# Placement of two batch-0 gate/up units around the last attention group in a statically ordered, hand-synchronised decoder-layer kernel

A Trainium2 kernel in raw Bass, reviewed for correctness before it was run.

## The reference

~~~python
import numpy as np
import jax
import jax.numpy as jnp
def _softmax(x, axis=-1):
    return jax.nn.softmax(x, axis=axis)
def _gelu(x):
    return jax.nn.gelu(x, approximate=True)
def _silu(x):
    return jax.nn.silu(x)
def _sigmoid(x):
    return jax.nn.sigmoid(x)
def _layernorm(x, axis=-1, eps=1e-05):
    m = jnp.mean(x, axis=axis, keepdims=True)
    v = jnp.var(x, axis=axis, keepdims=True)
    return (x - m) / jnp.sqrt(v + eps)
def _scatter_add(tgt, idx, src, axis=0):
    return tgt.at[idx].add(src)
def _segment_sum(src, seg, n):
    return jax.ops.segment_sum(src, seg, n)
kernel_name = 'mk_decoder_postln_d1_seqx_r4_4ed880'
def setup_inputs(seed: int=0):
    np.random.seed(seed)
    _w = jnp.asarray
    def _rec_inputs():
        import jax
        import jax.numpy as jnp
        _rk = jax.random.key(seed)
        x = 0.0001212 + 1 * jax.random.normal(jax.random.fold_in(_rk, 1), (4, 512, 512), jnp.float32)
        _lenS = 512 - jax.random.randint(jax.random.fold_in(_rk, 7), (4,), 0, max(1, 512 // 4) + 1, jnp.int32)
        _lenS2 = 512 - jax.random.randint(jax.random.fold_in(_rk, 8), (4,), 0, max(1, 512 // 4) + 1, jnp.int32)
        _ctx_2048P = jax.random.normal(jax.random.fold_in(_rk, 11), (4, 16, 512), jnp.float32)
        _ctx_2048c = jax.random.dirichlet(jax.random.fold_in(_rk, 511), 0.3 * jnp.ones((16,), jnp.float32), (4, 512))
        _ctx_2048t = jnp.einsum('bsk,bkd->bsd', _ctx_2048c, _ctx_2048P)
        _ctx_2048t = _ctx_2048t * jax.lax.rsqrt(jnp.mean(jnp.square(_ctx_2048t)) + 1e-12) * 0.953939
        ctx_2048 = 0.000173663 + 1.0001 * (_ctx_2048t + 0.3 * jax.random.normal(jax.random.fold_in(_rk, 611), (4, 512, 512), jnp.float32))
        return (x, ctx_2048)
    x, ctx_2048 = _rec_inputs()
    def _L0_attn_setup():
        import jax, jax.numpy as jnp
        import numpy as np
        import math
        HIDDEN = 512
        NUM_HEADS = 16
        HEAD_SIZE = HIDDEN // NUM_HEADS
        BATCH = 2
        SEQ = 512
        key = jax.random.key(seed)
        k_x, k_wq, k_bq, k_wo, k_bo = jax.random.split(key, 5)
        scale_in = 1.0 / math.sqrt(HIDDEN)
        return {'x': jax.random.normal(k_x, (BATCH, SEQ, HIDDEN), dtype=jnp.float32), 'Wqkv': jax.random.normal(k_wq, (HIDDEN, 3 * HIDDEN), dtype=jnp.float32) * scale_in, 'bqkv': jax.random.normal(k_bq, (3 * HIDDEN,), dtype=jnp.float32) * 0.01, 'Wo': jax.random.normal(k_wo, (HIDDEN, HIDDEN), dtype=jnp.float32) * scale_in, 'bo': jax.random.normal(k_bo, (HIDDEN,), dtype=jnp.float32) * 0.01}
    _L0_attn_all = _L0_attn_setup()
    _L0_attn_in = {k: v for k, v in _L0_attn_all.items() if k in ('Wqkv', 'bqkv', 'Wo', 'bo')}
    del _L0_attn_all
    def _L0_xattn_setup():
        import jax, jax.numpy as jnp
        import numpy as np
        B_DIM, T_DIM, C_DIM = (16, 256, 512)
        def _wkv(w, u, k, v):
            Bn, Tn, Cn = k.shape
            NEG_INF = jnp.float32(-1e+38)
            def step(carry, kv_t):
                p, q, o = carry
                kt, vt = kv_t
                no = jnp.maximum(o, u + kt)
                A = jnp.exp(o - no)
                E = jnp.exp(u + kt - no)
                y = (A * p + E * vt) / (A * q + E)
                no2 = jnp.maximum(w + o, kt)
                A2 = jnp.exp(w + o - no2)
                E2 = jnp.exp(kt - no2)
                return ((A2 * p + E2 * vt, A2 * q + E2, no2), y)
            init = (jnp.zeros((Bn, Cn), k.dtype), jnp.zeros((Bn, Cn), k.dtype), jnp.full((Bn, Cn), NEG_INF, k.dtype))
            kT = jnp.moveaxis(k, 1, 0)
            vT = jnp.moveaxis(v, 1, 0)
            _, yT = jax.lax.scan(step, init, (kT, vT))
            return jnp.moveaxis(yT, 0, 1)
        key = jax.random.key(seed)
        k1, k2, k3, k4 = jax.random.split(key, 4)
        w = -jnp.exp(jax.random.normal(k1, (C_DIM,), jnp.float32))
        u = jax.random.normal(k2, (C_DIM,), jnp.float32)
        k = jax.random.normal(k3, (B_DIM, T_DIM, C_DIM), jnp.float32)
        v = jax.random.normal(k4, (B_DIM, T_DIM, C_DIM), jnp.float32)
        return {'B': B_DIM, 'T': T_DIM, 'C': C_DIM, 'w': w, 'u': u, 'k': k, 'v': v}
    _L0_xattn_all = _L0_xattn_setup()
    _L0_xattn_in = {k: v for k, v in _L0_xattn_all.items() if k in ('w', 'u')}
    del _L0_xattn_all
    def _L0_ffn_setup():
        import jax, jax.numpy as jnp
        import numpy as np
        ZERO_POINT = 128.0
        def _dequant(wq, scale):
            return (wq.astype(jnp.float32) - ZERO_POINT) * scale[:, None]
        key = jax.random.key(seed)
        ks = jax.random.split(key, 7)
        H, I = (512, 2048)
        B, S = (2, 512)
        hidden_state = jax.random.normal(ks[0], (B, S, H), dtype=jnp.float32)
        gate_w = jax.random.randint(ks[1], (I, H), 0, 64, dtype=jnp.int32)
        up_w = jax.random.randint(ks[2], (I, H), 0, 64, dtype=jnp.int32)
        down_w = jax.random.randint(ks[3], (H, I), 0, 64, dtype=jnp.int32)
        gate_scale = jax.random.uniform(ks[4], (I,), dtype=jnp.float32) * 0.02
        up_scale = jax.random.uniform(ks[5], (I,), dtype=jnp.float32) * 0.02
        down_scale = jax.random.uniform(ks[6], (H,), dtype=jnp.float32) * 0.02
        return {'hidden_state': hidden_state, 'gate_w': gate_w, 'gate_scale': gate_scale, 'up_w': up_w, 'up_scale': up_scale, 'down_w': down_w, 'down_scale': down_scale}
    _L0_ffn_all = _L0_ffn_setup()
    _L0_ffn_in = {k: v for k, v in _L0_ffn_all.items() if k in ('gate_w', 'gate_scale', 'up_w', 'up_scale', 'down_w', 'down_scale')}
    del _L0_ffn_all
    return {'x': x, 'ctx_2048': ctx_2048, 'L0_attn_Wqkv': _L0_attn_in['Wqkv'], 'L0_attn_bqkv': _L0_attn_in['bqkv'], 'L0_attn_Wo': _L0_attn_in['Wo'], 'L0_attn_bo': _L0_attn_in['bo'], 'L0_xattn_w': _L0_xattn_in['w'], 'L0_xattn_u': _L0_xattn_in['u'], 'L0_ffn_gate_w': _L0_ffn_in['gate_w'], 'L0_ffn_gate_scale': _L0_ffn_in['gate_scale'], 'L0_ffn_up_w': _L0_ffn_in['up_w'], 'L0_ffn_up_scale': _L0_ffn_in['up_scale'], 'L0_ffn_down_w': _L0_ffn_in['down_w'], 'L0_ffn_down_scale': _L0_ffn_in['down_scale']}
def reference(x, ctx_2048, L0_attn_Wqkv, L0_attn_bqkv, L0_attn_Wo, L0_attn_bo, L0_xattn_w, L0_xattn_u, L0_ffn_gate_w, L0_ffn_gate_scale, L0_ffn_up_w, L0_ffn_up_scale, L0_ffn_down_w, L0_ffn_down_scale):
    import jax
    import jax.numpy as jnp
    def _L0_attn_ref(x, Wqkv, bqkv, Wo, bo):
        import jax, jax.numpy as jnp
        import numpy as np
        import math
        HIDDEN = 512
        NUM_HEADS = 16
        HEAD_SIZE = HIDDEN // NUM_HEADS
        BATCH = 2
        SEQ = 512
        b, s, _ = x.shape
        kqv = x @ Wqkv + bqkv
        kqv = kqv.reshape(b, s, 3, NUM_HEADS, HEAD_SIZE)
        q = kqv[:, :, 0]
        k = kqv[:, :, 1]
        v = kqv[:, :, 2]
        scores = jnp.einsum('bsnh,btnh->bnst', k, q) / math.sqrt(HEAD_SIZE)
        ones = jnp.ones_like(scores)
        scores = jnp.triu(scores) + -10000.0 * jnp.tril(ones, k=-1)
        attn = jax.nn.softmax(scores, axis=2)
        out = jnp.einsum('bnkq,bknh->bqnh', attn, v)
        out = out.reshape(b, s, NUM_HEADS * HEAD_SIZE)
        return out @ Wo + bo
    def _L0_xattn_ref(B, T, C, w, u, k, v):
        import jax, jax.numpy as jnp
        import numpy as np
        B_DIM, T_DIM, C_DIM = (16, 256, 512)
        def _wkv(w, u, k, v):
            Bn, Tn, Cn = k.shape
            NEG_INF = jnp.float32(-1e+38)
            def step(carry, kv_t):
                p, q, o = carry
                kt, vt = kv_t
                no = jnp.maximum(o, u + kt)
                A = jnp.exp(o - no)
                E = jnp.exp(u + kt - no)
                y = (A * p + E * vt) / (A * q + E)
                no2 = jnp.maximum(w + o, kt)
                A2 = jnp.exp(w + o - no2)
                E2 = jnp.exp(kt - no2)
                return ((A2 * p + E2 * vt, A2 * q + E2, no2), y)
            init = (jnp.zeros((Bn, Cn), k.dtype), jnp.zeros((Bn, Cn), k.dtype), jnp.full((Bn, Cn), NEG_INF, k.dtype))
            kT = jnp.moveaxis(k, 1, 0)
            vT = jnp.moveaxis(v, 1, 0)
            _, yT = jax.lax.scan(step, init, (kT, vT))
            return jnp.moveaxis(yT, 0, 1)
        return _wkv(w, u, k, v)
    def _L0_ffn_ref(hidden_state, gate_w, gate_scale, up_w, up_scale, down_w, down_scale):
        import jax, jax.numpy as jnp
        import numpy as np
        ZERO_POINT = 128.0
        def _dequant(wq, scale):
            return (wq.astype(jnp.float32) - ZERO_POINT) * scale[:, None]
        Wg = _dequant(gate_w, gate_scale)
        Wu = _dequant(up_w, up_scale)
        Wd = _dequant(down_w, down_scale)
        g = jnp.einsum('bsh,ih->bsi', hidden_state, Wg)
        u = jnp.einsum('bsh,ih->bsi', hidden_state, Wu)
        h = jax.nn.silu(g) * u
        return jnp.einsum('bsi,hi->bsh', h, Wd)
    x = _layernorm(x + _L0_attn_ref(x, L0_attn_Wqkv, L0_attn_bqkv, L0_attn_Wo, L0_attn_bo), axis=-1)
    x = _layernorm(x + _L0_xattn_ref(4, 512, 512, L0_xattn_w, L0_xattn_u, x, ctx_2048), axis=-1)
    x = _layernorm(x + _L0_ffn_ref(x, L0_ffn_gate_w, L0_ffn_gate_scale, L0_ffn_up_w, L0_ffn_up_scale, L0_ffn_down_w, L0_ffn_down_scale), axis=-1)
    return x
_drawn_inputs = setup_inputs
def setup_inputs(seed=0):
    import zlib
    import numpy as np
    out = dict(_drawn_inputs(seed))
    spreads = {}
    factors = {'L0_attn_bqkv': 3.601, 'L0_attn_bo': 2.924}
    for name, (base, spread) in spreads.items():
        noise = np.random.default_rng([zlib.crc32(name.encode()), seed]).standard_normal(out[name].shape)
        drawn = base * np.exp(spread * noise) if base else spread * noise
        out[name] = jnp.asarray(drawn.astype(out[name].dtype))
    for name, factor in factors.items():
        out[name] = (out[name] * factor).astype(out[name].dtype)
    return out
~~~

## The kernel before

This version passed the check below.

Parts that the change does not touch are left out, as marked.

~~~python
from contextlib import ExitStack
import concourse.bass as bass
from concourse import mybir
ALU = mybir.AluOpType
ACT = mybir.ActivationFunctionType
F32 = mybir.dt.float32
F16 = mybir.dt.float16
BF16 = mybir.dt.bfloat16
B, S, D, NH, HD, I = 4, 512, 512, 16, 32, 2048
P = 128
T = S // P
NG = B * T
NHG = 4 * NG
IT = I // P
WS = 64.0
SC = 1.0 / (float(HD) ** 0.5 * WS * WS)
EPS = 1e-5
EOFF = {0: 0, 1: 128, 2: 384, 3: 768}
ALL = (0, 1, 2, 3, 4, 5, 6, 7)
TRI = ((2,), (1, 3), (0,))
TOFF = {0: 0, 1: 512, 3: 896, 2: 1024}
TBASE = {0: 1024, 1: 512, 2: 0}
CHUNKS = ((0, 128), (512, 640), (1024, 1536), (128, 512), (640, 1024))
SBANK, TBANK, GBANK = (0, 1, 2), (3, 4), (5, 6, 7)
CONSTS = ("ident", "mask", "cnt", "clip", "lt", "bv")
CONSTS2 = ("bo", "wc", "uc", "gs", "us")
PVS = 2
WKV_AT = {(0, 0): (6, 6), (0, 1): (6, 14), (0, 2): (7, 6), (0, 3): (7, 13), (1, 0): (13, 4), (1, 1): (14, 4), (1, 2): (15, 2)}
WKV_IN = {(1, 3): (0, 6), (2, 0): (0, 16), (2, 1): (0, 18), (2, 2): (1, 2), (2, 3): (1, 6), (3, 0): (1, 16),
          (3, 1): (1, 18), (3, 2): (2, 2), (3, 3): (2, 6)}
YT_IN, X2_IN, WO_IN, ZERO_IN = (10, 11, 12, 13), (16, 16, 17, 17), (6, 7, 8, 9), 7
COPIES_ON_DVE = (0, 1, 2, 3, 4, 5, 8, 9, 10, 11, 12)
VCUT, WCUT, WCUT2 = 12, 3, 12
QOFF, V0, V1, U0, U1, U2, W0, W1, W2, W3 = 11, 2, 11, 3, 4, 13, 3, 12, 0, 6
EARLY, E0, YTS, ZPS, WOS, X2S, ZGS = 4, 9, 2, 2, 4, 6, 2
XLOAD, XSPLIT = (14, 15, 18, 19), (1, 2, 5, 6)
NSLOT, SP2, HOLD = (3, 1, 1, 1), 3, 11
# ... lines 38 to 70 left out
def early(b, it):
    return b == 0 and it < EARLY
def on_dve(H, item):
    return item == 0 and H // 4 in COPIES_ON_DVE
EMPTIED = {
# ... lines 76 to 91 left out
def timetable():
# ... lines 93 to 148 left out
        add("weigh", H, i)
        late(2, lambda: add("exp", H, i))
    def turn(H, item):
        tt.unit("turn", H, item, pool=TBANK[n_turn[0] % 2:][:1])
        n_turn[0] += 1
        add("turn", H, item)
        late(0, lambda: add("et2" if on_dve(H, item) else "et", H, item))
    def spread(n, which):
        tt.unit("spread", n, which)
        add("spread", n, which)
        if which == 0:
            late(1, lambda: add("eb", n))
    def normed(n, hold):
        def first():
            add("t1", n)
            add("t2", n)
        tt.unfinished.discard(("pv", n))
        late(2, first)
        return lambda: (late(1, lambda: add("t3", n)), late(1 + hold, lambda: add("oh", n)),
                        late(4 + hold, lambda: add("ol", n)))
    def wkv(b, c):
        def ek():
            if b or c:
                tt.flush(("divide", *divmod(T * b + c - 1, T), T - 1))
            add("ek", b, c)
        tt.flush(("norm", 0, b, 0, T))
        tt.unit("x1t", b, c)
        add("x1t", b, c)
        late(1, ek)
        late(2, lambda: add("scan_q", b, c))
        late(3, lambda: add("scan_p", b, c))
        for k in range(T):
            late(4 + k, lambda k=k: add("divide", b, c, k))
    def yt(b, t):
        def residual():
            add("r2", b, t)
            if t == T - 1:
                add("rstd", 1, b, 0, T)
                late(1, lambda: add("norm", 1, b, 0, T))
                if b + 1 < B:
                    add("load_ct", b + 1)
        tt.flush(("divide", b, T - 1, T - 1))
        tt.unit("yt", b, t)
        add("yt", b, t)
        late(3, residual)
    def x2t(b, c):
        tt.flush(("norm", 1, b, 0, T))
        tt.unit("x2t", b, c)
        add("x2t", b, c)
        add("x2h", b, c)
        add("x2l", b, c)
    def gu_parts(b, it, pools):
        def part(p):
            name = "gate" if p < 2 else "up"
            if p % 2 == 0:
                tt.unit(name, b, it, pool=pools[p // 2])
                tt.unfinished.add((name, b, it))
            add(name, b, it, p % 2)
            if p % 2:
                tt.unfinished.discard((name, b, it))
            if p == 1:
                add("th", b, it)
                if early(b, it):
                    add("aa", b, it)
            if p == 3:
                add("hf", b, it)
                add("hh", b, it)
                add("hl", b, it)
        return [lambda p=p: part(p) for p in range(4)]
    def gu(b, it):
        for u in gu_parts(b, it, (ALL, ALL)):
            u()
    def y(b, t):
        tt.unit("y", b, t)
        add("y", b, t)
        add("yd", b, t)
        add("r3", b, t)
        add("rstd", 2, b, t, t + 1)
        late(1, lambda: last(b, t))
    def last(b, t):
        add("norm", 2, b, t, t + 1)
        add("out", b, t)
    add("loads")
    add("split_x", 0, 0)
    add("split_w", 0)
    for k in (1, 2, 3):
        add("split_x", 0, k)
    add("split_w", 1)
    add("scale_bqk")
    add("split_w", 2)
    for u in qk_units(0):
        u()
    tick()
    tick()
    add("split_w", 3)
    add("split_w", 4)
    for u in v_units(0):
        u()
        tick()
    for i in (3, 2, 1, 0):
        score(0, i)
        weigh(0, i)
        tick()
    extra = {}
    def at(n, slot, *piece):
        extra.setdefault((n, slot), []).append(piece)
    at(1, 1, "load_second")
    at(1, 6, "small")
    at(2, WOS, "split_wo")
    for k in range(T):
        at(3, 3, "load_f", "wu", k)
    for b in range(B):
        at(b + 1, 3, "load_rest", b)
        at(b + 3, 8, "add_bo", b)
    for k in range(T):
        at(7, 4 * k + ZPS, "zero", "wu", k)
    for piece, place in WKV_AT.items():
        at(*place, "wkv", *piece)
    for t in range(T):
        at(8, YTS + (14 - YTS) * t // 3, "yt", 0, t)
    for b in range(B - 1):
        for k in range(T):
            at(4 * b + 1 + XLOAD[k] // 16, XLOAD[k] % 16, "load_x", b + 1, k)
            at(4 * b + 2, XSPLIT[k], "split_x", b + 1, k)
    for k in range(T):
        at(NG - 2, X2S, "load_f", "wg", k)
        at(NG - 2, X2S + 3 * k, "x2t", 0, k)
        at(NG - 1, ZGS + 2 * k, "zero", "wg", k)
    at(8, 0, "load_ds")
    calls = {"wkv": wkv, "yt": yt, "x2t": x2t}
    slot_turn = ((1, 2), None, (0, 0), (0, 1))
    rest = {}
    def finish(n, slot):
        g = (n + 1) % T
        s0 = NSLOT[g]
        if slot == s0:
            tt.unit("sv", n)
            add("sv", n)
            spread(n, 0)
            rest[n] = normed(n, HOLD if g == 1 and n >= T else 0)
        if slot == s0 + SP2:
            spread(n, 1)
            rest[n]()
    for n in range(NG):
        b, g = divmod(n, T)
        qs = qk_units(n + 2) if n + 2 < NG else []
        if n == 0:
            todo = [(qk_units(1), 0, 6), (qs, 9, 16)]
        elif g == T - 1:
            vs = v_units(b + 1) if b + 1 < B else []
            todo = [(vs[:VCUT], V0, V1), (qs, V1, 16)]
            if b == B - 1:
                todo = [([u for it in range(EARLY) for u in gu_parts(0, it, (GBANK, GBANK))], E0, 16)]
        elif b == B - 1:
            wos = wo_units(b - 1) if g == 0 else wos
            todo = ([(qs, 4, 10), (wos[:6], 10, 16)], [(wos[6:], 3, 11), (qs, 11, 16)], [])[g]
        elif g == 0:
            wos = wo_units(b - 1)
            todo = [(qs, U1, U2), (wos[:WCUT], U2, 16)]
        elif g == 1 and b:
            todo = [(wos[WCUT:WCUT2], W0, W1), (qs, W1, 16)]
        elif g == 2 and b:
            todo = [(wos[WCUT2:], W2, W3), (qs, QOFF, 16)]
        else:
            todo = [(qs, QOFF, 16)]
        per = [[] for _ in range(16)]
        for units, s0, s1 in todo:
            for k, u in enumerate(units):
                per[s0 + k * (s1 - s0) // len(units)].append(u)
        for slot in range(16):
            h, k = divmod(slot, 4)
            H = 4 * n + h
            tick()
            if H + 1 < NHG:
                score(H + 1, 3 - k)
            if n and slot == PVS:
                tt.unit("pv", n - 1)
                tt.unfinished.add(("pv", n - 1))
                add("pv", n - 1)
            if slot_turn[k] and H >= slot_turn[k][0]:
                turn(H - slot_turn[k][0], slot_turn[k][1])
            if H + 1 < NHG:
                weigh(H + 1, 3 - k)
            if n:
                finish(n - 1, slot)
            for u in per[slot]:
                u()
            for what, *a in extra.get((n, slot), ()):
                if what in calls:
                    calls[what](*a)
                else:
                    add(what, *a)
                    if what == "split_wo":
                        add("load_ct", 0)
        add("emx", n)
        late(1, lambda n=n: add("expand", n))
    tt.pool = ALL
    for k in range(T):
        add("load_f", "wd", k)
    turn(NHG - 1, 2)
    tt.unit("pv", NG - 1)
    add("pv", NG - 1)
    spread(NG - 1, 0)
    tt.unit("sv", NG - 1)
    add("sv", NG - 1)
    rest[NG - 1] = normed(NG - 1, 0)
    tick()
    spread(NG - 1, 1)
    rest[NG - 1]()
    tick()
    wo3 = wo_units(B - 1)
    beside = {}
    for piece, place in WKV_IN.items():
        beside.setdefault(place, []).append(lambda piece=piece: wkv(*piece))
    for t in range(T):
        beside.setdefault((0, WO_IN[t]), []).extend(wo3[3 * t:3 * t + 3])
        for b in range(1, B):
            beside.setdefault((b - 1, YT_IN[t]), []).append(lambda b=b, t=t: yt(b, t))
            beside.setdefault((b - 1, X2_IN[t]), []).append(lambda b=b, t=t: x2t(b, t))
    for b in range(B):
        for it in range(0 if b else EARLY, IT):
            gu(b, it)
            tick()
            if b == 0 and 0 <= it - ZERO_IN < IT // 2:
                add("zero", "wd", 2 * (it - ZERO_IN))
                add("zero", "wd", 2 * (it - ZERO_IN) + 1)
            for u in beside.get((b, it), ()):
                u()
            tick()
        for t in range(T):
            y(b, t)
            for u in beside.get((b, IT + t), ()):
                u()
            for _ in range(4):
                tick()
    tt.flush()
    return tt
class Waiting:
    def __init__(self, e):
        self.e, self.had = e, {}
    def wait_ge(self, sem, value):
        if self.had.get(id(sem), 0) < value:
            self.had[id(sem)] = value
            self.e.wait_ge(sem, value)
def decoder_layer(nc, xT, x, ctxT, wqkv, bqk, bv, wo, bo, wcol, ucol, gateT, gsc, upT, usc, downT, dsc,
                  cmask, ccnt, clt, out):
    with ExitStack() as ctx:
        build(nc, ctx, xT, x, ctxT, wqkv, bqk, bv, wo, bo, wcol, ucol, gateT, gsc, upT, usc, downT, dsc,
              cmask, ccnt, clt, out)
def build(nc, ctx, xT, x, ctxT, wqkv, bqk, bv, wo, bo, wcol, ucol, gateT, gsc, upT, usc, downT, dsc,
          cmask, ccnt, clt, out):
    def sb(stack, name, shape, dt):
        return stack.enter_context(nc.sbuf_tensor(name, shape, dt))
    wu = sb(ctx, "wu", [P, T, I], F16)
    woh, wol = sb(ctx, "woh", [P, T, D], F16), sb(ctx, "wol", [P, T, D], F16)
    X = [sb(ctx, f"x{b}", [P, T, D], F32) for b in range(B)]
    CT = sb(ctx, "ct", [P, T, S], F32)
    EK, EKV = (sb(ctx, n, [P, S], F32) for n in ("ek", "ekv"))
    EK2S = [sb(ctx, f"ek2_{k}", [P, S], F32) for k in (0, 1)]
    G2, C2 = (sb(ctx, n, [P, IT], F32) for n in ("g2", "c2"))
    PS, QS_ = sb(ctx, "ps", [P, S + 1], F32), sb(ctx, "qs_", [P, S + 1], F32)
    MASK, IDENT = sb(ctx, "mask", [P, S], F32), sb(ctx, "ident", [P, P], F32)
    LT = sb(ctx, "lt", [P, P + 16], F32)
    SUF = sb(ctx, "suf", [P, B, 16], F32)
    CNT, CLIP = sb(ctx, "cnt", [P, 16], F32), sb(ctx, "clip", [P, T], F32)
    BO = sb(ctx, "bo", [P, D], F32)
    DS = BO
    BQK, BV = sb(ctx, "bqk", [P, 8], F32), sb(ctx, "bv", [P, T], F32)
    WC, UC = sb(ctx, "wc", [P, T], F32), sb(ctx, "uc", [P, T], F32)
    EW, NMU, MU2 = sb(ctx, "ew", [P, T], F32), sb(ctx, "nmu", [P, T], F32), sb(ctx, "mu2", [P, T], F32)
    GS, US, GT, CC = (sb(ctx, n, [P, IT], F32) for n in ("gs", "us", "gt", "cc"))
    NT, HALF = sb(ctx, "nt", [P, 1], F32), sb(ctx, "half", [P, T], F32)
    NM, DEN, EM, D2 = (sb(ctx, n, [P, 4, 16], F32) for n in ("nm", "den", "em", "d2"))
    ST, MV = sb(ctx, "st", [P, 12, T, 6], F32), sb(ctx, "mv", [P, 12, T, 2], F32)
    VE, RS = sb(ctx, "ve", [P, 12, T], F32), sb(ctx, "rs", [P, 12, T], F32)
    with ExitStack() as a:
        wqh, wql = sb(a, "wqh", [P, T, 3 * D], F16), sb(a, "wql", [P, T, 3 * D], F16)
        QS, KS = sb(a, "qs", [P, 2, 4, S], F16), sb(a, "ks", [P, 2, 4, S], F16)
        XT = sb(a, "xt", [P, 2, S], F32)
        xh, xl = sb(a, "xh", [P, T, S], F16), sb(a, "xl", [P, T, S], F16)
        HILO = {"q": sb(a, "qhl", [P, 2, S], F16), "k": sb(a, "khl", [P, 2, S], F16)}
        VV = sb(a, "v", [P, 2, T, D], F32)
        EE = sb(a, "ee", [P, 7 * 1280], F32)
        RX, EX, EB = (sb(a, n, [P, S], F32) for n in ("rx", "ex", "eb"))
        oh, ol = sb(a, "oh", [P, T, S], F16), sb(a, "ol", [P, T, S], F16)
    with ExitStack() as f:
        wg = sb(f, "wg", [P, T, I], F16)
        RINGS = [(sb(f, f"th{k}", [P, S], F32), sb(f, f"hf{k}", [P, S], F32)) for k in (0, 1)]
        wd = sb(f, "wd", [P, IT, D], F16)
        x2h, x2l = sb(f, "x2h", [P, 2, T, S], F16), sb(f, "x2l", [P, 2, T, S], F16)
        HS = [(sb(f, f"hh{it}", [P, S], BF16), sb(f, f"hl{it}", [P, S], F16)) for it in range(IT)]
        sb(f, "pad1", [P, 15 * 256], F32)
        RINGS.append((sb(f, "th2", [P, S], F32), sb(f, "hf2", [P, S], F32)))
        YS = sb(f, "ys", [P, 2, D], F32)
    E = [EE[:, k * 1280:(k + 1) * 1280] for k in range(3)]
    ET = [EE[:, (k + 3) * 1280:(k + 4) * 1280] for k in range(4)]
    STG = EE[:, 0:T * 3 * D].rearrange("p (k n) -> p k n", k=T)
    PSB = ctx.enter_context(nc.psum_tensor("psb", [P, 8, 512], F32))
    SCR = nc.dram_tensor("parts", (NG, 2, 2, P, S), F16).ap()
    xTk = xT.rearrange("(k p) t -> k p t", p=P)
    wk = wqkv.rearrange("(k p) n -> p k n", p=P)
    outT = out.rearrange("(b t p) d -> b t p d", p=P, t=T)
    WF = {"wu": (wu, upT), "wg": (wg, gateT), "wd": (wd, downT)}
    const_of = {"ident": (IDENT[:], cmask[:, S:S + P]), "mask": (MASK[:], cmask[:, 0:S]), "cnt": (CNT[:], ccnt[:, 0:16]),
                "clip": (CLIP[:], ccnt[:, 16:20]), "lt": (LT[:], clt), "bv": (BV[:], bv), "bo": (BO[:], bo),
                "wc": (WC[:], wcol), "uc": (UC[:], ucol), "gs": (GS[:], gsc), "us": (US[:], usc)}
    tt = timetable()
    bank, before = tt.bank, tt.before
    sems = {}
    def sem(name):
        if name not in sems:
            sems[name] = ctx.enter_context(nc.semaphore("s_" + name))
        return sems[name]
    count, done = {}, {}
    for name, *a in tt.order:
        if name in ("qk", "v", "wo", "gate", "up") and a[-1] != (1 if name in ("gate", "up") else 2):
            continue
        key = (name, a[0]) if name == "zero" else (name, "qk".index(a[1])) if name == "put" else name
        count[key] = count.get(key, 0) + 1
        a = a[:-1] if name in ("qk", "v", "wo", "gate", "up") else a
        done[(name, *a)] = count[key]
    def by(name, *a):
        return sem(name), done[(name, *a)]
    def by_xt(b, k):
        return sem(f"xt{k}"), 16 * (b + 1)
    def by_split_w(c, k=T - 1):
        return sem("wl"), 4 * c + k + 1
    def by_split_x(b, k):
        return sem(f"xl{k % 2}"), 2 * b + k // 2 + 1
    def by_put(n, kind):
        return sem(f"put{kind}"), 16 * (n + 1)
    def by_stack(n, kind):
        return sem(f"stack{kind}{n % 2}"), 64 * (n // 2 + 1)
    def by_norm(kind, b, t):
        return sem(f"norm{kind}"), 4 * b + t + 1
    def by_zero(name, k):
        return sem("zero_" + name), k + 1
    def by_consts():
        return sem("consts"), 16 * len(CONSTS)
    def by_consts2():
        return sem("consts2"), 16 * len(CONSTS2)
    def by_emptied(unit):
        last = before[unit]
        return by(*EMPTIED[last[0]](*last[1:])) if last else None
    def ring(b, it):
        z = b * IT + it
        return RINGS[z % 2 if z < EARLY else (z - EARLY) % 3]
    def ring_had(b, it):
        z = b * IT + it
        return max([k + 1 for k in range(z) if ring(0, k) is ring(b, it)], default=0)
    def parts_of(w):
        return [(c, a0, a1) for c, (a0, a1) in enumerate(CHUNKS) if a0 <= w < a1][0]
    def staged(b, k):
        return CT[:, k, :] if b == 0 and k >= 2 else XT[:, k % 2, :]
    block = ctx.enter_context(nc.Block())
    @block.tensor
    def _(e):
        pe = Waiting(e)
        def emptied(unit):
            if before[unit]:
                pe.wait_ge(*by_emptied(unit))
        def qk(n, kind, p):
            b, g = divmod(n, T)
            c0 = (0 if kind == "q" else D) + g * P
            bk = bank["qk", n, kind]
            if p == 0:
                emptied(("qk", n, kind))
                pe.wait_ge(*by_split_w(parts_of(c0)[0]))
                for k in range(T):
                    pe.wait_ge(*by_split_x(b, k))
            wt, xt = ((wqh, xh), (wqh, xl), (wql, xh))[p]
            for k in range(T):
                mm = e.matmul(PSB[:, bk, :], wt[:, k, c0:c0 + P], xt[:, k, :], start=(p == 0 and k == 0),
                              stop=(p == 2 and k == T - 1))
            if p == 2:
                mm.then_inc(sem("qk"), 1)
        def v(b, t, p):
            bk = bank["v", b, t]
            if p == 0:
                emptied(("v", b, t))
                pe.wait_ge(*by_split_w(2))
                for k in range(T):
                    pe.wait_ge(*by_split_x(b, k))
            xt, wt = ((xh, wqh), (xh, wql), (xl, wqh))[p]
            for k in range(T):
                mm = e.matmul(PSB[:, bk, :], xt[:, k, t * P:(t + 1) * P], wt[:, k, 2 * D:3 * D],
                              start=(p == 0 and k == 0), stop=(p == 2 and k == T - 1))
            if p == 2:
                mm.then_inc(sem("v"), 1)
        def later(b):
            bk = bank["later", b]
            emptied(("later", b))
            pe.wait_ge(*by("vtake", b, T - 1))
            pe.wait_ge(*by_consts())
            for g in range(T):
                for j in range(1, T):
                    mm = e.matmul(PSB[:, bk, 4 * g:4 * g + 4], VV[:, b % 2, j, g * P:(g + 1) * P],
                                  LT[:, P + 4 * j:P + 4 * j + 4], start=(j == 1), stop=(j == T - 1))
            mm.then_inc(sem("later"), 1)
        def score(H, i):
            n, h = divmod(H, 4)
            sl, w = n % 2, P * (i + 1)
            emptied(("score", H, i))
            pe.wait_ge(*by_stack(n, "q"))
            pe.wait_ge(*by_stack(n, "k"))
            e.matmul(PSB[:, bank["score", H, i], 0:w], QS[:, sl, h, i * P:(i + 1) * P], KS[:, sl, h, 0:w],
                     start=True, stop=True).then_inc(sem("score"), 1)
        def turn(H, item):
            bk, base = bank["turn", H, item], TBASE[item]
            blocks = [(j, i) for j in TRI[item] for i in range(j, T)]
            emptied(("turn", H, item))
            pe.wait_ge(*by("exp", H, min(i for _, i in blocks)))
            pe.wait_ge(*by_consts())
            for j, i in blocks:
                o = TOFF[j] - base + (i - j) * P
                mm = e.transpose(PSB[:, bk, o:o + P], E[H % 3][:, EOFF[i] + j * P:EOFF[i] + (j + 1) * P], IDENT[:])
            mm.then_inc(sem("turn"), 1)
        def pv(n):
            b, g = divmod(n, T)
            bk = bank["pv", n]
            emptied(("pv", n))
# ... lines 570 to 626 left out
        def y(b, t):
            bk = bank["y", b, t]
            emptied(("y", b, t))
            for it in range(IT):
                pe.wait_ge(*by_zero("wd", it))
                pe.wait_ge(*by("hh", b, it))
                e.matmul(PSB[:, bk, :], HS[it][0][:, t * P:(t + 1) * P], wd[:, it, :], start=(it == 0), stop=False)
                pe.wait_ge(*by("hl", b, it))
                mm = e.matmul(PSB[:, bk, :], HS[it][1][:, t * P:(t + 1) * P], wd[:, it, :], start=False,
                              stop=(it == IT - 1))
            mm.then_inc(sem("y"), 1)
        for name, *a in tt.order:
# ... lines 639 to 676 left out
    def _(e):
# ... lines 678 to 746 left out
        def x2_high(b, c):
            act.wait_ge(*by("x2t", b, c))
            if b >= 2:
                act.wait_ge(*by("up", b - 2, IT - 1))
            if b == 0:
                act.wait_ge(*by("qk", NG - 1, "k"))
# ... lines 753 to 1201 left out
def kernel(x, ctx_2048, L0_attn_Wqkv, L0_attn_bqkv, L0_attn_Wo, L0_attn_bo, L0_xattn_w, L0_xattn_u,
# ... lines 1203 to 1213 left out
    ins = {
# ... lines 1215 to 1217 left out
        "w": cols(L0_xattn_w, T), "u": cols(L0_xattn_u, T),
        "gateT": c(np.asarray(L0_ffn_gate_w).T), "gs": cols(L0_ffn_gate_scale, IT),
        "upT": c(np.asarray(L0_ffn_up_w).T), "us": cols(L0_ffn_up_scale, IT),
        "downT": c(np.asarray(L0_ffn_down_w).T),
        "ds": c(np.broadcast_to(np.asarray(L0_ffn_down_scale), (P, D))),
# ... lines 1223 to 1226 left out
    for name, a in ins.items():
        arrays[f"in_{name}"] = a
        args.append(nc.dram_tensor(f"in_{name}", a.shape, mybir.dt.from_np(a.dtype), kind="ExternalInput").ap())
    args.append(nc.dram_tensor("out_0", (B * S, D), F32, kind="ExternalOutput").ap())
# ... lines 1231 to 1234 left out
~~~

## The change

The tensor engine has little to do between the last attention transposes and the feed-forward loop, while other engines copy transposes, spread denominators and normalise. The change emits gate/up units 4 and 5 of batch 0 there: one before the last `pv`, one after the second `spread`. The main loop then starts at `EARLY + 2`, so every unit is still emitted once and in the same relative order.

~~~diff
--- before.py
+++ after.py
@@ -345,8 +345,9 @@
     tt.pool = ALL
     for k in range(T):
         add("load_f", "wd", k)
     turn(NHG - 1, 2)
+    gu(0, EARLY)
     tt.unit("pv", NG - 1)
     add("pv", NG - 1)
     spread(NG - 1, 0)
     tt.unit("sv", NG - 1)
@@ -354,8 +355,9 @@
     rest[NG - 1] = normed(NG - 1, 0)
     tick()
     spread(NG - 1, 1)
     rest[NG - 1]()
+    gu(0, EARLY + 1)
     tick()
     wo3 = wo_units(B - 1)
     beside = {}
     for piece, place in WKV_IN.items():
@@ -365,9 +367,9 @@
         for b in range(1, B):
             beside.setdefault((b - 1, YT_IN[t]), []).append(lambda b=b, t=t: yt(b, t))
             beside.setdefault((b - 1, X2_IN[t]), []).append(lambda b=b, t=t: x2t(b, t))
     for b in range(B):
-        for it in range(0 if b else EARLY, IT):
+        for it in range(0 if b else EARLY + 2, IT):
             gu(b, it)
             tick()
             if b == 0 and 0 <= it - ZERO_IN < IT // 2:
                 add("zero", "wd", 2 * (it - ZERO_IN))
~~~

## The check

The check is the build for the chip, then a run in the instruction-level simulator with its race detector on. The run must end, and the outputs must be finite and agree with the reference within bounds. The ways it can end:

A. it passes
B. a data race: two accesses to the same memory (SBUF, PSUM or DRAM) that nothing orders, a PSUM bank conflict among them
C. a semaphore race: a wait that different increments can meet, or an increment or clear that is not ordered with a wait and can change what the wait sees
D. deadlock or hang: instructions wait on each other for ever, whether the build finds the cycle, the simulator stops, or the run times out
E. NaN or inf turns up in an output or on the way
F. wrong values: finite, but they differ from the reference by more than the check allows
G. a read of memory that was never written or still holds another tile's data, or an access out of bounds
H. the build refuses the kernel: no space, an operand or instruction that the hardware rules do not allow, or a check of the builder such as low-precision accumulation
I. the chip stops the program with an error

## The review, before the run

All engines take their programs from the single list `tt.order`. An emission that moves therefore changes in-order blocking on every engine it touches, and the deferred items (`late`) matter most.

**Overlay of phases a and f.** Per partition, `wg` and rings 0 and 1 cover `wqh`/`wql` (0–24576). `wd` covers QS/KS, and `x2h`/`x2l` cover XT through `khl`. HS starts at 57344, where VV starts.
- HS[0..3] cover `VV[:,0]` and HS[4..7] cover `VV[:,1]`. Batch 3 uses slot 1, so HS[4] and HS[5] are V blocks j=0 and j=1, which `pv(15)` still reads.
- `EARLY = 4` is exactly this boundary. `gu(0, 4)` now precedes `pv(15)` on the tensor engine.
- If `hh(0,4)` was ordered only through gate following `pv` on that engine, it now races with `pv`.
- The visible style is explicit: `x2_high` waits on `by("qk", NG - 1, "k")` and on `up(b-2)`, although PE order already implies both. An explicit wait on `pv(15)` is therefore more likely.

**First cycle: the transpose copies.** `turn` ends with `late(0, ... "et")`, apparently emitted at the next tick.
- No tick lies between slot 15 and the new `gu(0, EARLY)`. `et(63,1)` and `et(63,2)` are then both pending, and neither goes to DVE because `on_dve` requires item 0.
- ScalarE would see `th(0,4)`, possibly `hh(0,4)`, and only then the two copies.
- `pv(15)` needs those copies. If `hh(0,4)` is on ScalarE and waits for `pv(15)`, the cycle is closed.

**Second cycle: spread and expand.** `expand(15)` is `late(1)` after slot 15. Only one tick passes before `gu(0, EARLY + 1)`, so `expand(15)` is still pending only if `late(1)` outlasts that tick.
- PE order is `spread(15,0)`, `spread(15,1)`, `gate(0,5)`, `up(0,5)`.
- If `spread` consumes what `expand` writes, PE stops at `spread`. If `expand(15)` is still pending, `hf(0,5)` stands ahead of it on its engine and waits for PE.
- `spread` has no flush. The old tail emitted no gate/up unit there.

**Third cycle: output projection.** `rest[NG-1]()` queues `ol(15)` with `late(4)`, which appears at the fourth tick.
- Old ticks before `wo3` at (0, 6): one, then two each for it=4 and 5, then one, making six. `ol` was already in the list.
- New ticks: one plus one, making two. `wo(3,0,2)` presumably reads `ol` and now precedes it.
- `gu(0, 7)` follows after the third tick, still before `ol(15)`. If `ol` shares an engine with `th`, `hf`, `hh` or `hl`, that engine waits for PE and PE waits for `ol`.
- `WO_IN[0] = 6` was a legal place under the old tick count. A flush inside `wo_units` would save this path, but its body is not shown.

**Checked and safe.**
- Each (0, it) is emitted once: 0–3 in group 15, 4 and 5 in the tail, 6–15 in the loop.
- Semaphore values come from `done`, built from the final order. Gate/up order is unchanged, so counts match.
- `ring(0,4)` and `ring(0,5)` are rings 0 and 1, over `wql`. Ring 2, over ET[3], is first used by it=6, after `pv`.
- Operands: `x2t(0,*)` is emitted in group 14 and `zero wg` in group 15, both earlier.
- Banks: if `unit` takes the oldest bank, gate(0,4) and up(0,4) get score banks whose `exp` is already listed.
- No `beside` key falls on it=4 or 5, and `ZERO_IN = 7` is still reached.
- Arithmetic, shapes and dtypes are untouched.

**Least trusted:** the tail from `turn(NHG - 1, 2)` to `wo3`, where PE work now runs ahead of deferred producers and the four ticks that went with units 4 and 5 are gone.

Chances: A 0.19, B 0.15, C 0.01, D 0.58, E 0.01, F 0.02, G 0.02, H 0.02, I 0.00

Forecast: D

## The result

The version deadlocked.

~~~text
DeadlockException: Deadlock detected!
simulate(): machine quiescent with 42 timeline(s) still parked — deadlock:
  core 0 I-3139: parked on DeviceAcquire { device: Engine { engine: PE, component: WAIT_STAGE }, role: OTHER, parts: DeviceParts { mask: 65535, mode: 0 } }
  core 0 I-3139: parked on SemWait { wait: SyncWait { sync_type: semaphore, id: 116, ant_name: Some("s_et"), wait_mode: sem_ge_imm, wait_value: Some(148), wait_reg: None }, receive_overhead_ns: 29 }
  core 0 I-3140: parked on DeviceAcquire { device: Engine { engine: PE, component: WAIT_STAGE }, role: OTHER, parts: DeviceParts { mask: 65535, mode: 0 } }
  core 0 I-3141: parked on DeviceAcquire { device: Engine { engine: PE, component: WAIT_STAGE }, role: OTHER, parts: DeviceParts { mask: 65535, mode: 0 } }
  core 0 I-3142: parked on DeviceAcquire { device: Engine { engine: PE, component: WAIT_STAGE }, role: OTHER, parts: DeviceParts { mask: 65535, mode: 0 } }
  core 0 I-3143: parked on DeviceAcquire { device: Engine { engine: PE, component: WAIT_STAGE }, role: OTHER, parts: DeviceParts { mask: 65535, mode: 0 } }
  core 0 I-3144: parked on DeviceAcquire { device: Engine { engine: PE, component: WAIT_STAGE }, role: OTHER, parts: DeviceParts { mask: 65535, mode: 0 } }
  core 0 I-3145: parked on DeviceAcquire { device: Engine { engine: PE, component: WAIT_STAGE }, role: OTHER, parts: DeviceParts { mask: 65535, mode: 0 } }
  core 0 I-3146: parked on DeviceAcquire { device: Engine { engine: PE, component: WAIT_STAGE }, role: OTHER, parts: DeviceParts { mask: 65535, mode: 0 } }
  core 0 I-3147: parked on DeviceAcquire { device: Engine { engine: PE, component: ISSUE_QUEUE }, role: OTHER, parts: DeviceParts { mask: 65535, mode: 0 } }
  core 0 I-6287: parked on SemWait { wait: SyncWait { sync_type: semaphore, id: 123, ant_name: Some("s_pv"), wait_mode: sem_ge_imm, wait_value: Some(16), wait_reg: None }, receive_overhead_ns: 4 }
  core 0 I-7869: parked on SemWait { wait: SyncWait { sync_type: semaphore, id: 151, ant_name: Some("s_th"), wait_mode: sem_ge_imm, wait_value: Some(6), wait_reg: None }, receive_overhead_ns: 11 }
  core 0 I-8938: parked on SemWait { wait: SyncWait { sync_type: semaphore, id: 153, ant_name: Some("s_hh"), wait_mode: sem_ge_imm, wait_value: Some(5), wait_reg: None }, receive_overhead_ns: 35 }
  core 0 I-8940: parked on DeviceAcquire { device: Engine { engine: Pool, component: WAIT_STAGE }, role: OTHER, parts: DeviceParts { mask: 65535, mode: 0 } }
[cut]
~~~

## The repair

A later version passed the same check. Against the failing version:

~~~diff
--- before.py
+++ after.py
@@ -340,18 +340,19 @@
                     add(what, *a)
                     if what == "split_wo":
                         add("load_ct", 0)
         add("emx", n)
         late(1, lambda n=n: add("expand", n))
     tt.pool = ALL
     for k in range(T):
         add("load_f", "wd", k)
     turn(NHG - 1, 2)
+    tick()
     gu(0, EARLY)
     tt.unit("pv", NG - 1)
     add("pv", NG - 1)
     spread(NG - 1, 0)
     tt.unit("sv", NG - 1)
     add("sv", NG - 1)
     rest[NG - 1] = normed(NG - 1, 0)
     tick()
     spread(NG - 1, 1)
~~~

## Why

**The lines.** The new `gu(0, EARLY)` sits directly after `turn(NHG - 1, 2)`, with no `tick()` between them. `turn` does not list its copy at once. It ends with `late(0, lambda: add("et2" if on_dve(H, item) else "et", H, item))`, which appears to be listed at the next tick. `late` and `tick` are in lines left out, but the repair bears this reading out.

**The order that results.** The last tick before the tail opens slot 15 of the last group. `turn(63, 1)` comes later in that slot and `turn(63, 2)` follows the loop, so both copies are still pending. The listed order becomes:

1. the turns (63,1) and (63,2);
2. gate, `th`, up, `hf`, `hh`, `hl` of (0,4);
3. `pv(15)`, `spread(15, 0)`, `sv(15)`;
4. a tick, which lists `et(63,1)` and `et(63,2)`.

**The numbers.** There are 64 heads with three turns each, so 192 turns. `COPIES_ON_DVE` names 11 groups, so 44 item-0 copies become `et2`. That leaves 148 `et`, and `wait_value: Some(148)` on `s_et` is the very last one, `et(63,2)`. The PE instruction parked on it is `pv(15)`, by its place in the order.

`s_pv` at 16 is `pv(15)`, the sixteenth. `hh(0,0)` to `hh(0,3)` are the first four, so `s_hh` at 5 is `hh(0,4)`, not yet done. `s_th` at 6 is `th(0,5)`.

**The cycle.** `hh(0,4)` must wait for `pv(15)`, because its buffer lies over V that `pv(15)` reads. HS begins 57344 bytes into the overlay, as VV does. Each HS pair is 2048 bytes and each VV slot 8192, so HS[4] lies on block 0 of `VV[:, 1]`, the slot of batch 3.

In the listed order, `hh(0,4)` stands ahead of the two `et` on their engine, and `pv(15)` stands after `up(0,4)` on PE. `hh(0,4)` waits for `pv(15)`. `pv(15)` waits for `et(63,2)`. `et(63,2)` cannot issue behind `hh(0,4)`. The waiters on `s_th` and `s_hh` are consequences.

**The repair.** Its one line, `tick()` before `gu(0, EARLY)`, lists both copies ahead of unit 4. The turns they copy are ahead of them on PE, so they can finish. `pv(15)` can then run and release `hh(0,4)`. This cures the cycle, and no wait is removed or weakened. The version with it passed the same check. The rest of the printed diff is context.

**Not settled.** The tool text does not name the engine of the `s_pv` waiter, and the bodies of `hh` and `et` and most of `pv` are left out. That this waiter is `hh(0,4)`, sharing an engine with `et`, is inferred from the order, the overlay and the repair. The extra tick also moves `expand(15)` earlier, ahead of `gu(0, EARLY)`. Whether the review's second cycle alone would have deadlocked was not run.

## On a chip

The chip should hang too, though it was not run there. The Trainium skill's pages "TensorE: Matmul & The Clock Gate" and "Debugging Trainium Hangs" say that ScalarE and VectorE run their queues in strict order, that TensorE moves only weight loads ahead, and that an unsatisfiable set of semaphore waits is a cause of hangs. The simulator is therefore not merely objecting.

## The review in hindsight

The forecast was right and named the cycle the run shows. The deciding step was noticing that "No tick lies between slot 15 and the new `gu(0, EARLY)`. `et(63,1)` and `et(63,2)` are then both pending", joined to the overlay sum that puts HS[4] on V of batch 3. The `hh` wait was rightly left conditional, since its body is left out.

One step that the runs do not bear out is the third cycle: "New ticks: one plus one, making two. `wo(3,0,2)` presumably reads `ol` and now precedes it." The tick count is correct. The repair, however, adds its tick before `rest[NG-1]()`, so the distance from that call to `wo3` is the same two ticks in the version that passed. That path therefore did not deadlock; a flush in `wo_units`, or `ol` on an engine that is not held up, would explain it, and the review left both open.

The second cycle is neither confirmed nor refuted, because the repair's tick also moves `expand(15)` earlier.

## What to carry to other kernels

When engines take their in-order programs from one list with deferred entries, inserting work changes what stands ahead of every entry still pending. Before moving a unit earlier, list the pending entries, and for each engine check whether the moved unit waits on something that needs one of them. Aliased buffers need this check too: a write into reused space must be ordered after the last reader, so check that no input of that reader is still pending behind the write on the same engine. Semaphore totals can be exactly right and the order still close a cycle.
